# A change to a kernel

A Trainium2 kernel in raw Bass. Each change is traced through the code before it is run; then its result is given, and at the end why.

## The inputs

From the reference program:

~~~python
kernel_name = 'mk_seq_postln_d2_jaxref_r8_9d0209'
~~~

The reference program's inputs, by name, type and shape:

~~~text
L0_attn_input: float32 [8, 512, 128]
L0_attn_qkv: float32 [128, 3, 16, 64]
L0_attn_q_bias: float32 [16, 64]
L0_attn_positional: float32 [32, 16, 64]
L0_attn_out_kernel: float32 [1024, 128]
L0_attn_out_bias: float32 [128]
L0_ffn_Wg: float32 [128, 8]
L0_ffn_bg: float32 [8]
L0_ffn_W1: float32 [8, 128, 256]
L0_ffn_b1: float32 [8, 256]
L0_ffn_W2: float32 [8, 256, 128]
L0_ffn_b2: float32 [8, 128]
L1_attn_wq: float32 [128, 128]
L1_attn_bq: float32 [128]
L1_attn_wk: float32 [128, 128]
L1_attn_bk: float32 [128]
L1_attn_wv: float32 [128, 128]
L1_attn_bv: float32 [128]
L1_attn_wo: float32 [128, 128]
L1_attn_bo: float32 [128]
L1_attn_wfq: float32 [128, 128]
L1_attn_bfq: float32 [128]
L1_attn_wfg: float32 [128, 128]
L1_attn_bfg: float32 [128]
L1_attn_up: float32 [16, 1, 8]
L1_attn_uz: float32 [16, 1, 8]
L1_ffn_gate_w: float32 [128, 8]
L1_ffn_w1: float32 [8, 128, 512]
L1_ffn_w2: float32 [8, 512, 128]
~~~

## The kernel

This version passes the check below. Parts that the changes do not touch are left out, as marked.

~~~python
from contextlib import ExitStack
import numpy as np
import concourse.bass as bass
from concourse import mybir
F32 = mybir.dt.float32
F16 = mybir.dt.float16
BF16 = mybir.dt.bfloat16
U32 = mybir.dt.uint32
ALU = mybir.AluOpType
ACT = mybir.ActivationFunctionType
AX = mybir.AxisListType
ds = bass.ds
P = 128
B, S, D = 8, 512, 128
# ... lines 15 to 78 left out
def layer_norm_apply(nc, dve, m, n, y, mv, rstd, out):
    dve.wait_ge(m.rstd_ready, n + 1)
    for c in range(QC):
        last = nc.vector.tensor_scalar(out[:, c, :], y[:, c, :], mv[:, c, 0:1], rstd[:, c:c + 1],
                                       ALU.subtract, ALU.mult)
# ... lines 84 to 91 left out
def setup_phase(nc, io, m):
    with ExitStack() as ctx:
        sb = lambda name, shape, dt: ctx.enter_context(nc.sbuf_tensor(name, shape, dt))
        sem = lambda name: ctx.enter_context(nc.semaphore(name))
# ... lines 96 to 169 left out
        def _(dve):
# ... lines 171 to 175 left out
            for b in range(B):
                dve.wait_ge(xt_hi, b + 1)
                nc.vector.tensor_tensor(m.xt_l[:, b * S:(b + 1) * S], tp[b % 2][:, :], m.xt_h[:, b * S:(b + 1) * S],
                                        ALU.subtract).then_inc(xt_lo, 1)
# ... lines 180 to 193 left out
            for lo, hi, src in parts:
                steps.done(nc.vector.tensor_tensor(m.w_l[:, :, lo:hi], src, m.w_h[:, :, lo:hi], ALU.subtract))
# ... lines 196 to 201 left out
            nc.vector.tensor_tensor(m.wo_l[:, :, :], wo_raw[:, :, :], m.wo_h[:, :, :], ALU.subtract)
            for h in range(2):
                nc.vector.tensor_tensor(m.k_l[h][:, :], tab32[:, :], m.k_h[h][:, :], ALU.subtract)
# ... lines 205 to 212 left out
            nc.vector.tensor_tensor(m.w_l[:, :, 64:192], wps[:, :, :].rearrange("p a (b n) -> p (a b) n", n=P),
                                    m.w_h[:, :, 64:192], ALU.subtract)
        @block.gpsimd
        def _(pool):
# ... lines 217 to 226 left out
            for hi, lo, src in kv:
                nc.gpsimd.tensor_tensor(lo, src, hi, ALU.subtract)
def rel_attention_phase(nc, io, m):
    with ExitStack() as ctx:
        sb = lambda name, shape, dt: ctx.enter_context(nc.sbuf_tensor(name, shape, dt))
        sem = lambda name: ctx.enter_context(nc.semaphore(name))
# ... lines 233 to 488 left out
        def _(dve):
# ... lines 490 to 519 left out
            def o_low(n):
                dve.wait_ge(o_hi, n + 1)
                nc.vector.tensor_tensor(o_l[:, :], pv_ps[:, :], o_h[:, :], ALU.subtract).then_inc(o_lo, 1)
# ... lines 523 to 574 left out
        def _(pool):
            def split(rows, src, hi, lo, chain_n):
# ... lines 577 to 580 left out
                return nc.gpsimd.tensor_tensor(lo, src, hi, ALU.subtract)
# ... lines 582 to 607 left out
def moe_top2_phase(nc, io, m):
    with ExitStack() as ctx:
        sb = lambda name, shape, dt: ctx.enter_context(nc.sbuf_tensor(name, shape, dt))
        sem = lambda name: ctx.enter_context(nc.semaphore(name))
        FC = F0 // P
        w1_h, w1_l = (sb(n, [P, E0 * F0], F16) for n in ("w1_h", "w1_l"))
        w2_h, w2_l = (sb(n, [P, E0 * FC * D], F16) for n in ("w2_h", "w2_l"))
        wg_h, wg_l = (sb(n, [P, E0], F16) for n in ("wg_h", "wg_l"))
        b1_cols = sb("b1_cols", [P, E0 * FC], F32)
# ... lines 617 to 624 left out
        hid32 = [[sb(f"hid32_{k}{c}", [P, S], F32) for c in range(FC)] for k in range(2)]
        hid_h = [[sb(f"hid_h{k}{c}", [P, S], F16) for c in range(FC)] for k in range(2)]
        hid_l = [[sb(f"hid_l{k}{c}", [P, S], F16) for c in range(FC)] for k in range(2)]
# ... lines 628 to 639 left out
        h_mm, h_relu, h_hi, h_lo = ([sem(f"f_{n}{c}") for c in range(FC)] for n in ("h_mm", "h_relu", "h_hi", "h_lo"))
        y_out = [sem(f"f_y_out{k}") for k in range(2)]
        y_mm, aw_split = sem("f_y_mm"), sem("f_aw_split")
        def schedule(eng, unit, stats, norm):
            def tile(t, behind):
# ... lines 645 to 653 left out
                half = E0 // 2 * t + E0 // 2 - 1
                unit(E0 * t + E0 - 2, half, 0, t, E0 - 1, t, E0 - 2)
                unit(E0 * t + E0 - 1, half, 1, t + 1, 0, t, E0 - 1)
# ... lines 657 to 673 left out
        def _(pe):
            for t in range(B):
# ... lines 676 to 680 left out
                if t == 0:
                    pe.wait_ge(m.f0_loaded, m.F0_LOADS)
                    nc.tensor.transpose(hid_ps[0][:, 0:E0 * FC], m.b1_rows[:, :], m.ident[0:E0 * FC, 0:E0 * FC]).then_inc(b1_mm, 1)
# ... lines 684 to 704 left out
            def hidden(n, k, t, e):
                for c in range(FC):
# ... lines 707 to 712 left out
            def unit(n, half, k, tn, en, t, e):
                hidden(n + 1, 1 - k, tn, en)
                pe.wait_ge(y_out[k], half + 1)
                w_hi, w_lo = ([w[:, ds((e * FC + f) * D, D)] for f in range(FC)] for w in (w2_h, w2_l))
                for f in range(FC):
                    pe.wait_ge(h_hi[f], n + 1)
                    for c in range(QC):
                        cs = slice(c * P, (c + 1) * P)
                        nc.tensor.matmul(y_ps[k][:, cs], hid_h[k][f][:, cs], w_hi[f], start=(f == 0 and c == 0), stop=False,
                                         skip_group_check=True)
                        nc.tensor.matmul(y_ps[k][:, cs], hid_h[k][f][:, cs], w_lo[f], start=False, stop=False,
                                         skip_group_check=True)
                for f in range(FC):
                    pe.wait_ge(h_lo[f], n + 1)
                    for c in range(QC):
                        cs = slice(c * P, (c + 1) * P)
                        mm = nc.tensor.matmul(y_ps[k][:, cs], hid_l[k][f][:, cs], w_hi[f], start=False,
                                              stop=(f == FC - 1), skip_group_check=True)
                mm.then_inc(y_mm, 1)
            pe.wait_ge(w_split, 4)
            pe.wait_ge(b1_out, 1)
            hidden(0, 0, 0, 0)
            biases()
            schedule(pe, unit, lambda t: None, lambda t: None)
        @block.scalar
        def _(act):
            nc.scalar.preload_act_table(ACT.Exp)
            for t in range(B):
                act.wait_ge(xt_mm, t + 1)
                nc.scalar.activation(m.xt_h[:, t * S:(t + 1) * S], tok_ps[t % 4], ACT.Copy).then_inc(xt_hi, 1)
                if t == 0:
                    act.wait_ge(b1_mm, 1)
                    nc.scalar.activation(b1_cols[:, :], hid_ps[0][:, 0:E0 * FC], ACT.Copy).then_inc(b1_out, 1)
            act.wait_ge(shifted, 1)
            nc.scalar.activation(logit[:, :, :], logit[:, :, :], ACT.Exp).then_inc(exps_done, 1)
            def relu(n, k, e):
                for c in range(FC):
                    act.wait_ge(h_mm[c], n + 1)
                    nc.scalar.activation(hid32[k][c][:, :], hid_ps[2 * k + c][:, :], ACT.Relu,
                                         bias=b1_cols[:, ds(e * FC + c, 1)]).then_inc(h_relu[c], 1)
                    if c == 0:
                        nc.scalar.activation(hid_h[k][c][:, :], hid_ps[2 * k + c][:, :], ACT.Relu,
                                             bias=b1_cols[:, ds(e * FC + c, 1)]).then_inc(h_hi[c], 1)
            act.wait_ge(b1_out, 1)
            relu(0, 0, 0)
            for k in range(2):
                act.wait_ge(ct_mm, k + 1)
                nc.scalar.activation(comb_t_h[:, k * S:(k + 1) * S], xt_ps[k][0:QC * E0, :], ACT.Copy).then_inc(ct_out, 1)
            schedule(act, lambda n, half, k, tn, en, t, e: relu(n + 1, 1 - k, en), lambda t: None, lambda t: None)
        @block.vector
        def _(dve):
            steps = Steps(dve, dsteps)
            dve.wait_ge(m.f0_loaded, m.F0_LOADS)
            nc.vector.tensor_copy(wg_h[:, :], m.wg_raw[:, :]).then_inc(wg_split, 1)
            dve.wait_ge(wg_split, 1)
            nc.vector.tensor_tensor(wg_l[:, :], m.wg_raw[:, :], wg_h[:, :], ALU.subtract).then_inc(wg_split, 1)
            nc.vector.tensor_copy(b2_h[:, :], m.b2_blocks[:, :]).then_inc(wg_split, 1)
            dve.wait_ge(wg_split, 3)
            nc.vector.tensor_tensor(b2_l[:, :], m.b2_blocks[:, :], b2_h[:, :], ALU.subtract).then_inc(wg_split, 1)
            for t in range(B):
                dve.wait_ge(xt_hi, t + 1)
                nc.vector.tensor_tensor(m.xt_l[:, t * S:(t + 1) * S], tok_ps[t % 4], m.xt_h[:, t * S:(t + 1) * S],
                                        ALU.subtract).then_inc(xt_lo, 1)
            dve.wait_ge(lg_mm, B)
            lg_ps = y_ps[0][:, 0:NCH * E0].rearrange("p (c e) -> p c e", e=E0)
            steps.step(nc.vector.tensor_tensor(logit[:, :, :], lg_ps, m.bg_bc[:, :].unsqueeze(1).to_broadcast([P, NCH, E0]), ALU.add))
            steps.step(nc.vector.tensor_reduce(lmax[:, :], logit[:, :, :], AX.X, ALU.max))
            nc.vector.tensor_tensor(logit[:, :, :], logit[:, :, :], lmax[:, :].unsqueeze(2).to_broadcast([P, NCH, E0]),
                                    ALU.subtract).then_inc(shifted, 1)
            dve.wait_ge(exps_done, 1)
            wide = lambda a: a[:, :].unsqueeze(2).to_broadcast([P, NCH, E0])
            iota = m.iota8[:, :].unsqueeze(1).to_broadcast([P, NCH, E0])
            full = lambda a: a[:, :, :]
            steps.step(nc.vector.tensor_scalar(full(held), full(logit), 1.0, -float(E0), ALU.is_ge, ALU.mult))
            steps.step(nc.vector.tensor_tensor(full(held), full(held), iota, ALU.add))
            steps.step(nc.vector.tensor_reduce(best[:, :], full(held), AX.X, ALU.min))
            steps.step(nc.vector.tensor_tensor(full(pick[0]), full(held), wide(best), ALU.is_equal))
            steps.step(nc.vector.scalar_tensor_tensor(full(left), full(pick[0]), -2.0, full(logit), ALU.mult, ALU.add))
            steps.step(nc.vector.tensor_reduce(second[:, :], full(left), AX.X, ALU.max))
            steps.done(nc.vector.tensor_scalar(share[:, :], second[:, :], 1.0, None, ALU.add))
            steps.step(nc.vector.tensor_tensor(full(held), full(left), wide(second), ALU.is_ge))
            steps.done(nc.vector.reciprocal(share[:, :], share[:, :]))
            steps.step(nc.vector.scalar_tensor_tensor(full(held), full(held), -float(E0), iota, ALU.mult, ALU.add))
            steps.step(nc.vector.tensor_reduce(best[:, :], full(held), AX.X, ALU.min))
            steps.step(nc.vector.tensor_tensor(full(pick[1]), full(held), wide(best), ALU.is_equal))
            steps.step(nc.vector.tensor_tensor(full(pick[1]), full(pick[1]), wide(second), ALU.mult))
            steps.step(nc.vector.tensor_tensor(full(comb), full(pick[0]), full(pick[1]), ALU.add))
            nc.vector.tensor_tensor(full(comb), full(comb), wide(share), ALU.mult).then_inc(comb_done, 1)
            for k in range(2):
                ks = slice(k * S, (k + 1) * S)
                dve.wait_ge(ct_out, k + 1)
                nc.vector.tensor_tensor(comb_t_l[:, ks], xt_ps[k][0:QC * E0, :], comb_t_h[:, ks], ALU.subtract).then_inc(ct_lo, 1)
            for t in range(B):
                dve.wait_ge(b2_mm, t + 1)
                xs = m.x[:, t * QC:(t + 1) * QC, :].rearrange("p c d -> p (c d)")
                nc.vector.tensor_tensor(xs, y_ps[t % 2][:, :], xs, ALU.add).then_inc(b2_out, 1)
# ... lines 809 to 816 stand in the diff
                for c in range(QC):
                    xc = m_flat(m.x)[:, ds(t * S + c * D, D)]
                    ins = nc.vector.scalar_tensor_tensor(xc, y_ps[k][:, c * D:(c + 1) * D],
                                                         m_flat(comb)[:, ds(t * (QC * E0) + c * E0 + e, 1)], xc, ALU.mult, ALU.add)
                ins.then_inc(y_out[k], 1)
            def stats(t):
                dve.wait_ge(y_out[1], E0 // 2 * (t + 1) + 1)
                vector_gate(nc, m)
                layer_norm_stats(nc, dve, m, B + t, tokens(t), st, mv)
            def norm(t):
                layer_norm_apply(nc, dve, m, B + t, tokens(t), mv, rstd, tokens(t))
            tokens = lambda t: m_flat(m.x)[:, ds(t * S, S)].rearrange("p (c d) -> p c d", d=D)
            nc.vector.memset(m.gate_v[:, :], 0.0).then_inc(y_out[0], 1)
            nc.vector.memset(m.gate_v2[:, :], 0.0).then_inc(y_out[1], 1)
            high(0, 0)
            schedule(dve, unit, stats, norm)
# ... lines 833 to 840 stand in the diff
                nc.gpsimd.affine_select(out=hi[:, :], in_=flat, compare_op=ALU.is_ge, fill=0.0, base=0,
                                        pattern=[[1, flat.shape[-1]]], channel_multiplier=0).then_inc(w_split, 1)
            pool.wait_ge(w_split, 2)
            for lo, hi, raw in ((w1_l, w1_h, m.w1_raw), (w2_l, w2_h, m.w2_raw)):
                nc.gpsimd.tensor_tensor(lo[:, :], m_flat(raw), hi[:, :], ALU.subtract).then_inc(w_split, 1)
            pool.wait_ge(m.a_loaded, m.A_LOADS)
            matrices = []
            for k in range(5):
                raw, hi, lo = (t[:, k, :] for t in (m.a_w, m.a_w_h, m.a_w_l))
                if k < 2:
                    raw = raw.rearrange("p (g h d) -> p g d h", g=4, h=4)
                    hi, lo = (t.rearrange("p (g d h) -> p g d h", g=4, h=4) for t in (hi, lo))
                matrices.append((raw, hi, lo))
            for raw, hi, lo in matrices:
                nc.gpsimd.tensor_copy(hi, raw).then_inc(aw_split, 1)
            pool.wait_ge(aw_split, 5)
            for raw, hi, lo in matrices:
                nc.gpsimd.tensor_tensor(lo, raw, hi, ALU.subtract)
            low(0, 0)
            schedule(pool, lambda n, half, k, tn, en, t, e: low(n + 1, 1 - k),
                     lambda t: layer_norm_gpsimd(nc, pool, m, B + t, mv, ve, rstd), lambda t: None)
def gauss_attention_phase(nc, io, m):
    with ExitStack() as ctx:
        sb = lambda name, shape, dt: ctx.enter_context(nc.sbuf_tensor(name, shape, dt))
        sem = lambda name: ctx.enter_context(nc.semaphore(name))
        G = 4
        SC = 64.0
        K_SCALE = SC * D1 ** -0.5
        w_h, w_l = m.a_w_h, m.a_w_l
        upz = sb("a_upz", [P, 2 * H1], F32)
        head_mask = sb("a_head_mask", [P, H1], F32)
        bk_s = sb("a_bk_s", [P, 1], F32)
        bf = sb("a_bf", [P, 1], F32)
        gbias = sb("a_gbias", [P, 1], F32)
        qsum = sb("a_qsum", [P, 1], F32)
        ident16 = sb("a_ident16", [P, P], F16)
        xs = sb("a_xs", [P, QC, D], F32)
        xt_h, xt_l = (sb(n, [P, S], F16) for n in ("a_xt_h", "a_xt_l"))
        q32, k32, c32, v32 = (sb(n, [P, S], F32) for n in ("a_q32", "a_k32", "a_c32", "a_v32"))
        q_h, q_l, k_h, k_l, coef_t = (sb(n, [P, S], F16) for n in ("a_q_h", "a_q_l", "a_k_h", "a_k_l", "a_coef_t"))
        epz = sb("a_epz", [P, QC, 2 * H1], F32)
        cent = sb("a_cent", [P, QC, H1], F32)
        ca, cb, cc = (sb(n, [P, QC, H1], F32) for n in ("a_ca", "a_cb", "a_cc"))
        coef = sb("a_coef", [P, QC, G, 8, G], F16)
        qop = sb("a_qop", [P, G, S], F16)
        kop = sb("a_kop", [P, G, G, S], F16)
        vaug = sb("a_vaug", [P, QC, H1, 32], F32)
        nm = [sb(f"a_nm{k}", [P, QC, G], F16) for k in range(2)]
        nm_t = [sb(f"a_nm_t{k}", [G, S], F16) for k in range(2)]
        pt = [[sb(f"a_pt{k}{r}", [P, 2, S], F32) for r in range(2)] for k in range(2)]
        pvs = sb("a_pvs", [P, S], F32)
        rsum = sb("a_rsum", [P, QC, G], F32)
        ctxt = sb("a_ctx", [P, QC, P], F32)
        ct_h, ct_l = (sb(n, [P, S], F16) for n in ("a_ct_h", "a_ct_l"))
        xres = sb("a_xres", [P, QC, D], F32)
        y = sb("a_y", [P, QC, D], F32)
        st = sb("a_st", [P, QC, 6], F32)
        mv = sb("a_mv", [P, QC, 2], F32)
        ve = sb("a_ve", [P, QC], F32)
        rstd = sb("a_rstd", [P, QC], F32)
        s_ps = [ctx.enter_context(nc.psum_tensor(f"a_s{k}", [P, S], F32)) for k in range(2)]
        st_ps = [ctx.enter_context(nc.psum_tensor(f"a_st{r}", [P, 2, S], F32)) for r in range(2)]
        pv_ps = ctx.enter_context(nc.psum_tensor("a_pv", [P, S], F32))
        misc = ctx.enter_context(nc.psum_tensor("a_misc", [P, S], F32))
        misc16 = misc[:, :].bitcast(F16)
        names = lambda *a: [sem("a_" + n) for n in a]
        setup_done, kzero, kconst, vset = names("setup_done", "kzero", "kconst", "vset")
        misc_mm, misc_out = names("misc_mm", "misc_out")
        xs_in, xt_hi, ct_hi, q_split, k_split, pool_steps = names("xs_in", "xt_hi", "ct_hi", "q_split", "k_split", "pool_steps")
        cf_steps, coef_done, vaug_done, pvs_done, ctx_steps, xres_done = names(
            "cf_steps", "coef_done", "vaug_done", "pvs_done", "ctx_steps", "xres_done")
        ln_dve, pv_mm, parts_out, cent_done, cf_pool = names("ln_dve", "pv_mm", "parts_out", "cent_done", "cf_pool")
        s_mm, max_done, st_mm, exp_done = ([sem(f"a_{n}{k}") for k in range(2)] for n in ("s_mm", "max_done", "st_mm", "exp_done"))
        op_in = [sem(f"a_op_in{g}") for g in range(G)]
        nm_in = [sem(f"a_nm_in{g}") for g in range(G)]
        OP_LOADS = (1 + G) * 16
        PARTS = 7 * 16
        q_dram = nc.dram_tensor("q_parts", (4, 32, G, S), F16).ap()
        k_dram = nc.dram_tensor("k_parts", (3, 32, G, S), F16).ap()
        PREP = ["XT", "Q", "K", "GB", "F", "PZ", "CF", "V"]
# ... lines 921 to 940 left out
        def schedule(eng, do):
# ... lines 942 to 952 left out
            def batch(kind, b):
                behind, own = kind != "first", kind != "tail"
                for at in range(SLOTS if own else 12):
# ... lines 956 to 960 left out
                    for half, table in ((0, MIDDLE), (1, END)):
                        step("scores", half, head, unit)
                        if half and kind == "tail" and at == 6:
                            step("value", b - 1, G - 1, QC - 1)
                        if half and s == 2 and (at < 8 and behind or at >= 8 and own):
# ... lines 966 to 1035 left out
        def _(pe):
# ... lines 1037 to 1086 left out
            def scores(half, head, unit):
                for c in range(2 * half, 2 * half + 2):
# ... lines 1089 to 1102 left out
                if unit and half and not first:
# ... lines 1104 to 1197 left out
        def _(dve):
# ... lines 1199 to 1211 left out
            def low(name, hi, lo, signal):
                def run(kind, b, nb):
                    used(kind, b, name)
                    dve.wait_ge(signal, nb + 1)
                    nc.vector.tensor_tensor(lo[:, :], misc[:, :], hi[:, :], ALU.subtract).then_inc(misc_out, 1)
# ... lines 1217 to 1231 left out
            def maxima(half, head, unit):
# ... lines 1233 to 1236 left out
                if hh == 0 and half == 0:
                    dve.wait_ge(nm_in[(g + 2) % G], 16 * (b + 1) if g >= 2 else 16 * b)
                for c in range(2 * half, 2 * half + 2):
# ... lines 1240 to 1263 left out
        def _(pool):
# ... lines 1265 to 1268 left out
            def split(name, src, hi, lo, done, at):
                def run(kind, b, nb):
# ... lines 1271 to 1276 left out
                    nc.gpsimd.tensor_tensor(lo[:, :], src[:, :], hi[:, :], ALU.subtract).then_inc(done, 1)
# ... lines 1278 to 1300 left out
            def polynomial(kind, b, nb):
# ... lines 1302 to 1309 left out
                for hi, lo, t in ((0, 2, ca), (3, 4, cb), (5, 6, cc)):
                    last = nc.gpsimd.tensor_tensor(coef[:, :, :, lo, :], by_group(t[:, :, :]), coef[:, :, :, hi, :], ALU.subtract)
# ... lines 1312 to 1316 left out
def moe_capacity_phase(nc, io, out, m):
    with ExitStack() as ctx:
        sb = lambda name, shape, dt: ctx.enter_context(nc.sbuf_tensor(name, shape, dt))
        sem = lambda name: ctx.enter_context(nc.semaphore("c_" + name))
        FC = F1 // P
# ... lines 1322 to 1337 left out
        hid = [sb(f"c_hid{k}", [P, FC, CAP], F32) for k in range(2)]
# ... lines 1339 to 1357 left out
        slots_done, tri_in, zeros_set, zeroed, scattered, xe_in, h_mm, relu_done, y_mm, y_out, stored = (sem(n) for n in (
            "slots_done", "tri_in", "zeros_set", "zeroed", "scattered", "xe_in", "h_mm", "relu_done", "y_mm", "y_out", "stored"))
# ... lines 1360 to 1365 left out
        def _(sp):
# ... lines 1367 to 1372 left out
            for e in range(E1):
                sp.wait_ge(y_out, e + 1)
# ... lines 1375 to 1401 left out
        def _(pe):
# ... lines 1403 to 1424 left out
            def hidden(e):
# ... lines 1426 to 1428 left out
                for f in range(FC):
# ... lines 1430 to 1432 left out
            def output(e):
                pe.wait_ge(relu_done, e + 1)
                if e >= 2:
                    pe.wait_ge(y_out, e - 1)
                for j in range(2):
                    for f in range(FC):
                        mm = nc.tensor.matmul(y_ps[e % 2][0:HALF, j * D:(j + 1) * D],
                                              hid[e % 2][:, f, j * HALF:(j + 1) * HALF], m.e_w2[:, e, f, :],
                                              start=(f == 0), stop=(f == FC - 1))
# ... lines 1442 to 1477 left out
        def _(dve):
# ... lines 1479 to 1484 left out
            steps.step(nc.vector.tensor_tensor(wg_l[:, :], m.e_wg[:, :], wg_h[:, :], ALU.subtract))
            def low_parts(t):
                dve.wait_ge(xt_hi, t + 1)
                nc.vector.tensor_tensor(m.xt_l[:, t * S:(t + 1) * S], tok_ps[t % 4], m.xt_h[:, t * S:(t + 1) * S],
                                        ALU.subtract).then_inc(xt_lo, 1)
            def shift(h):
# ... lines 1491 to 1493 left out
                nc.vector.tensor_tensor(logit[:, chunks(h), :], lg, wide(lmax[:, chunks(h)], count[h]), ALU.subtract).then_inc(shifted, 1)
# ... lines 1495 to 1545 left out
            for e in range(E1):
                dve.wait_ge(y_mm, e + 1)
                nc.vector.tensor_copy(ye[:, 2 * e:2 * e + 2, :], y_ps[e % 2][0:HALF, 0:2 * D].rearrange("p (j d) -> p j d", d=D)).then_inc(y_out, 1)
# ... lines 1549 to 1603 left out
        m.x = sb("x_tok", [P, NCH, D], F32)
# ... lines 1605 to 1676 left out
~~~

## The check

Each version is built for the chip and then run in the instruction-level simulator with its race detector on. The run must end, and the outputs must be finite and agree with the reference within bounds. A version can fail by a data race, a semaphore race, a deadlock, NaN or inf, wrong values, a read of memory that it has not written, or a refusal by the build. The simulator fills memory that was never written with NaN and refuses most reads of bytes that still belong to an earlier tile.

## Change 1, to the kernel above

~~~diff
--- before.py
+++ after.py
@@ -809,8 +809,6 @@
             def high(n, k):
                 dve.wait_ge(h_relu[1], n + 1)
                 nc.vector.tensor_copy(hid_h[k][1][:, :], hid32[k][1][:, :]).then_inc(h_hi[1], 1)
-                dve.wait_ge(h_hi[1], n + 1)
-                nc.vector.tensor_tensor(hid_l[k][1][:, :], hid32[k][1][:, :], hid_h[k][1][:, :], ALU.subtract).then_inc(h_lo[1], 1)
             def unit(n, half, k, tn, en, t, e):
                 high(n + 1, 1 - k)
                 dve.wait_ge(y_mm, n + 1)
@@ -833,8 +831,9 @@
         @block.gpsimd
         def _(pool):
             def low(n, k):
-                pool.wait_ge(h_hi[0], n + 1)
-                nc.gpsimd.tensor_tensor(hid_l[k][0][:, :], hid32[k][0][:, :], hid_h[k][0][:, :], ALU.subtract).then_inc(h_lo[0], 1)
+                for f in range(FC):
+                    pool.wait_ge(h_hi[f], n + 1)
+                    nc.gpsimd.tensor_tensor(hid_l[k][f][:, :], hid32[k][f][:, :], hid_h[k][f][:, :], ALU.subtract).then_inc(h_lo[f], 1)
             pool.wait_ge(m.f0_loaded, m.F0_LOADS)
             for hi, raw in ((w1_h, m.w1_raw), (w2_h, m.w2_raw)):
                 flat = m_flat(raw)
~~~

### Trace

1. The diff, in order.
   - Hunk 1, vector `high`: drops `dve.wait_ge(h_hi[1], n + 1)` and the subtract into `hid_l[k][1]` with its `h_lo[1]` increment.
   - Hunk 2, gpsimd `low`: loops `f` over `range(FC)`, waits on `h_hi[f]`, writes `hid_l[k][f]` and increments `h_lo[f]`. For f=0 this is the old body. No shape, PSUM bank or allocation changes.

2. Value of FC. `relu` fills `hid_h` only for c == 0, `high` fills index 1, and `hid_ps[2 * k + c]` pairs two buffers per k, so FC is 2. The moved operands are an F32 source and F16 `hi` and `lo`, all in SBUF. No PSUM operand reaches GpSimd, so the operands are legal.

3. Does the new Pool instruction read finished data? `hid_h[k][1]` is written by the copy carrying `h_hi[1]`, and Pool waits for n+1. That copy waited `h_relu[1]` >= n+1, so `hid32[k][1]` is written too. At n=0 both counts are 1; at n=5 both are 6. The increments of `h_hi[1]` all come from DVE and those of `h_lo[1]` all from Pool. Closed by `pool.wait_ge(h_hi[f], n + 1)`.

4. May Pool overwrite `hid_l[0][1]` at n=2 while PE reads the n=0 values? `h_hi[1]` = 3 needs `h_relu[1]` = 3, hence `h_mm[1]` = 3, hence PE `hidden(2)`. PE issues that in unit 1, after the matmuls of unit 0, and the Trainium skill's TensorE page says matmuls complete in program order. May ACT overwrite `hid32[0][1]`, or DVE `hid_h[0][1]`, at n=2 before Pool has read n=0? PE unit 0 waits `h_lo[1]` >= 1 before `hidden(2)` can be issued. The `hid_l` overwrite closes on Pool's own `pool.wait_ge(h_hi[f], n + 1)`, those of `hid32` and `hid_h` on `pe.wait_ge(h_lo[f], n + 1)`.

5. Deadlock? DVE unit n issues `high(n + 1, 1 - k)` before waiting `y_mm` n+1. Pool unit n needs only that copy, and PE unit n needs `low(n)` from the preceding Pool unit. At n=0, `high(0,0)` feeds `low(0,0)`, and `high(1,1)` precedes the first `y_mm` wait. Stats and norm follow the shared schedule, part of which is left out; the printed dependencies form no cycle.

6. What else did the removed wait order? It stood inside `high(n + 1, ...)`, the first call of DVE `unit(n)`. Reaching `h_hi[1]` >= n+2 meant the latest copy had completed, and on the strict FIFO vector queue it stood behind the `scalar_tensor_tensor` instructions of unit n-1. Those instructions use `xc = m_flat(m.x)[:, ds(t * S + c * D, D)]` as both input and output. Units of one tile with different `e` accumulate into the same bytes. Is unit n-1 still ordered before unit n?

7. Test at n=1, k=1, half=0, t=0. Unit 0 updates x columns 0..511 and its last instruction increments `y_out[0]` to 2. Unit 1 issues `high(2, 0)`, which waits `h_relu[1]` >= 3. That comes from ACT after PE `hidden(2)`, issued at the head of PE unit 1. Most of its lines are left out, but the operation itself uses hidden buffers, not `m.x` or `y_ps`. DVE then waits `y_mm` >= 2. PE unit 1 waits `y_out[1]` >= 1, satisfied by the initial memset, then `h_hi` >= 2 and `h_lo` >= 2. `h_hi[1]` = 2 came from `high(1, 1)`, issued before unit 0's updates of x. None of these carries completion of unit 0's updates.

8. Middle trip n=5, k=1, half=2: PE waits `y_out[1]` >= 3, meaning memset, unit 1 and unit 3. Unit 4 signals `y_out[0]`, which PE next waits on in unit 6. Last unit of tile 0, n=7 with E0=8: `y_out[1]` >= 4 covers unit 5, not unit 6. The chain therefore reaches two units back, whereas the accumulation reaches one unit back.

9. Does queue order close it? The vector page of the Trainium skill says that its DRAIN does not make a same-engine read-after-write safe without a semaphore. It also measures that one intervening DVE operation removed the stale read; here `high`'s copy intervenes. That makes wrong silicon values less likely, but it creates no semaphore ordering between the accesses. The kernel itself places self-waits where DVE reads its own results: `dve.wait_ge(wg_split, 1)`, and the `y_out[1]` wait in `stats`. With hunk 1, no printed wait separates the write of x in unit n-1 from its read in unit n.

10. Remaining places. The first unit's read of x after the bias adds is covered: PE waits `y_out[0]` >= 1, incremented by a memset issued after all `b2_out` adds. Stats keep their own wait. The moved Pool work itself is sound.

11. Weighing. The handoff of `hid_l`, `hid_h` and `hid32` closes, and no deadlock or illegal operand appears. The removed self-wait also ordered consecutive read-modify-writes of `m.x`; its loss leaves those of units 0 and 1 unordered. The forecast is a data race report on `m.x` in vector unit 1, ahead of any value comparison. The remaining doubt is the omitted schedule and hidden-bank lines.

Verdict before the run: it fails with a data race (chance of passing: 12 in 100).

### Result

The version failed with a data race.

~~~text
RaceCondition: Single-core race (core 0)
READ(x_tok) without proper synchronization with prior op WRITE(x_tok) which is DVE instruction #1482, but this READ is only synchronized with DVE instructions through #1481.
Prior Instruction I-4013 : DVE TensorScalarPtr wait:S[f_y_mm]>=1 out=[dt.float32@x_tok_set:[[4096, 128], [1, 128]]] in=[dt.float32@fps4_set:[[512, 128], [1, 128]], dt.float32@comb_set:[[256, 128], [1, 1]], dt.float32@x_tok_set:[[4096, 128], [1, 128]]] op0=AluOpType.mult reverse0=False op1=AluOpType.add reverse1=False apply_transpose=False is_tensor_scalar_addr=False is_scalar_tensor_tensor=True is_tensor_tensor_scan=False negate_second_output=False 
Current Instruction I-4020 : DVE TensorScalarPtr wait:S[f_y_mm]>=2 out=[dt.float32@x_tok_set:[[4096, 128], [1, 128]]] in=[dt.float32@fps5_set:[[512, 128], [1, 128]], dt.float32@comb_set+1:[[256, 128], [1, 1]], dt.float32@x_tok_set:[[4096, 128], [1, 128]]] op0=AluOpType.mult reverse0=False op1=AluOpType.add reverse1=False apply_transpose=False is_tensor_scalar_addr=False is_scalar_tensor_tensor=True is_tensor_tensor_scan=False negate_second_output=False 
~~~

## Trying a fix

Steps 6 to 9 found this: I-4013, waiting `f_y_mm` >= 1, is the last update of unit 0 (WRITE #1482); I-4020, waiting `f_y_mm` >= 2, is the first of unit 1. The repair restores DVE's self-wait behind `high`'s copy, which also covers every later unit.

~~~diff
--- before.py
+++ after.py
@@ -810,4 +810,5 @@
                 dve.wait_ge(h_relu[1], n + 1)
                 nc.vector.tensor_copy(hid_h[k][1][:, :], hid32[k][1][:, :]).then_inc(h_hi[1], 1)
+                dve.wait_ge(h_hi[1], n + 1)
             def unit(n, half, k, tn, en, t, e):
                 high(n + 1, 1 - k)
~~~

In unit 1, `high(2, 0)` issues its copy after unit 0's four updates, so waiting for `h_hi[1]` >= 3 puts them all before I-4020; the same holds one unit later each time. The copy needs only `h_relu[1]`, so the self-wait adds no cycle and no new count. The subtract stays on Pool. What remains is a second fault around the moved subtract that this one hid; its handoff mirrors the f=0 one, so that seems unlikely. Chance of passing: 93 in 100.

The patched version passed the check.

The pass confirms that the restored self-wait orders successive updates of `m.x`, and the check reported no second fault around the moved subtract; it was not run on a chip. The run to its end bears out the try's claim that the self-wait adds no cycle. It cures the fault with real completion ordering. One removed line returns and the subtract stays on Pool; DVE again waits for the next unit's copy before its updates. The cause calls I-4013 "the last update of unit 0"; its `x_tok_set` and `comb_set` carry no offset, so it is the first.

## Why change 1 failed

The rule comes from the message, and the Trainium skill's vector page agrees: DVE program order alone does not make a same-engine read-after-write safe. Before the change, the self-wait behind `high`'s copy protected these lines.

Chip harm is unclear. Three other column updates and a copy lie between the write and the read of the same columns. The page's loss of the stale read after one intervening operation is an observation, not a guarantee.

The trace in hindsight. The forecast was right, for the reported cause. Step 6 asked what else the removed wait ordered, and step 7 decided it with unit 1's counts.

Step 5 is false in "Pool unit n needs only that copy": its loop also waits for `h_hi[0]`, raised by ACT, to reach n+2. The no-cycle finding survives, and the patched version ran to its end. Step 5 also leaned on the left-out schedule, and step 7 left the omitted lines of `hidden` open; the report confirms that nothing there covered I-4013. Step 8 assumed E0=8; the message's `comb` stride of 256 and `x_tok` stride of 4096 with D=128 confirm it. The results do not settle the chip doubt of step 9.

To carry over. When work and its self-wait move to another engine, list every earlier instruction on the old queue that the wait covered, and check that each later access that depends on one of them is still ordered after its completion. An in-place accumulation across successive units, as here, needs that ordering to reach one unit back.
